# A change to a kernel

A Trainium2 kernel in Tile for eight cores. Each change is traced through the code before it is run; then its result is given, and at the end why.

## The inputs

From the reference program:

~~~python
kernel_name = 'mk_xattn_ffn_d2_seqx_r8_916309'
~~~

The reference program's inputs, by name, type and shape, before any split over the cores:

~~~text
x: bfloat16 [32, 64, 128]
ctx_1024: bfloat16 [32, 64, 128]
L0_xattn_Wq: bfloat16 [128, 128]
L0_xattn_bq: bfloat16 [128]
L0_xattn_Wk: bfloat16 [128, 128]
L0_xattn_bk: bfloat16 [128]
L0_xattn_Wv: bfloat16 [128, 128]
L0_xattn_bv: bfloat16 [128]
L0_xattn_Wo: bfloat16 [128, 128]
L0_xattn_bo: bfloat16 [128]
L0_ffn_w_gate: bfloat16 [128, 8]
L0_ffn_w_g: bfloat16 [8, 128, 176]
L0_ffn_w_u: bfloat16 [8, 128, 176]
L0_ffn_w_d: bfloat16 [8, 176, 128]
L1_xattn_Wq: bfloat16 [128, 128]
L1_xattn_bq: bfloat16 [128]
L1_xattn_Wk: bfloat16 [128, 128]
L1_xattn_bk: bfloat16 [128]
L1_xattn_Wv: bfloat16 [128, 128]
L1_xattn_bv: bfloat16 [128]
L1_xattn_Wo: bfloat16 [128, 128]
L1_xattn_bo: bfloat16 [128]
L1_ffn_gate_w: bfloat16 [128, 8]
L1_ffn_W1: bfloat16 [8, 128, 512]
L1_ffn_b1: bfloat16 [8, 512]
L1_ffn_W2: bfloat16 [8, 512, 128]
L1_ffn_b2: bfloat16 [8, 128]
~~~

## The kernel

This version passes the check below. Lines that stand in the diff are not repeated here, as marked.

~~~python
# ... lines 1 to 3 stand in the diff
ACT = mybir.ActivationFunctionType
ALU = mybir.AluOpType
AX = mybir.AxisListType
BF = mybir.dt.bfloat16
F16 = mybir.dt.float16
F32 = mybir.dt.float32
U32 = mybir.dt.uint32
EPS = 1e-5
def input_shard_spec():
    eight = ("core_a", "core_b", "hbm")
    return {"x": (eight, None, None), "ctx_1024": (eight, None, None)}
def _consts():
    p = np.arange(128)
    ident = np.eye(128, dtype=np.float16)
    mv = np.zeros((128, 2, 32), np.float16)
# ... lines 19 to 322 stand in the diff
~~~

## The check

Each version is built for the chip and then run in the instruction-level simulator with its race detector on. The run must end, and the outputs must be finite and agree with the reference within bounds. A version can fail by a data race, a semaphore race, a deadlock, NaN or inf, wrong values, a read of memory that it has not written, or a refusal by the build. The simulator fills memory that was never written with NaN and refuses most reads of bytes that still belong to an earlier tile. Tile gives a tile its slot at its first write; tiles of one tag take their slots in the order in which the code first writes them, while other ready work may be reordered; a deadlock over slots is found when the kernel is built.

## Change 1, to the kernel above

~~~diff
--- before.py
+++ after.py
@@ -1,3 +1,4 @@
+import contextlib
 import numpy as np
 import concourse.bass as bass
 from concourse import mybir
@@ -19,304 +20,314 @@
     for i in range(2):
         for c in range(32):
             mv[:, i, c] = (c // 8) == 2 * i + p // 64
-    c16 = np.concatenate([ident, mv.reshape(128, 64)], axis=1)
-    m4 = np.zeros((128, 4), np.float32)
+    m4 = np.zeros((128, 4), np.float16)
     for j in range(4):
-        m4[:, j] = ((p // 8) % 4 == j) / np.sqrt(8.0)
-    iota = np.tile(np.arange(8, dtype=np.float32), (128, 1))
-    c32 = np.concatenate([m4, iota, np.eye(128, dtype=np.float32)], axis=1)
-    return np.ascontiguousarray(c16), np.ascontiguousarray(c32)
+        m4[:, j] = (p // 8) % 4 == j
+    return np.ascontiguousarray(np.concatenate([ident, mv.reshape(128, 64), m4], axis=1))
 def kernel(tc, ins, outs):
     nc = tc.nc
-    c16_np, c32_np = _consts()
-    c16_d = nc.inline_tensor(c16_np, name="c16")
-    c32_d = nc.inline_tensor(c32_np, name="c32")
+    c16_d = nc.inline_tensor(_consts(), name="c16")
     out = outs[0]
     NC0, NC1 = 11, 32
-    import contextlib
+    RS8 = float(1.0 / np.sqrt(8.0))
     with contextlib.ExitStack() as es:
         cp = es.enter_context(tc.sbuf_pool(name="cp", bufs=1))
         wk = es.enter_context(tc.sbuf_pool(name="wk", bufs=2))
-        hp_ = es.enter_context(tc.sbuf_pool(name="hp", bufs=3))
+        hp_ = es.enter_context(tc.sbuf_pool(name="hp", bufs=4))
         pres = es.enter_context(tc.psum_pool(name="pres", bufs=1))
-        pmisc = es.enter_context(tc.psum_pool(name="pmisc", bufs=1))
+        big_ = es.enter_context(tc.psum_pool(name="pbig", bufs=6))
+        def big(shape, dt, name):
+            return big_.tile(shape, dt, name=name, tag="big")
+        nc.scalar.preload_act_table_set("natural_log_exp_and_others")
         x_sb = cp.tile([128, 2, 128], BF, name="x_sb")
         ctx_sb = cp.tile([128, 2, 128], BF, name="ctx_sb")
-        c16 = cp.tile([128, 192], F16, name="c16t")
-        c32 = cp.tile([128, 140], F32, name="c32t")
+        c16 = cp.tile([128, 196], F16, name="c16t")
         wn = [cp.tile([128, 4, 128], BF, name=f"wn{l}") for l in range(2)]
-        tokview = lambda a: a.rearrange("b s d -> (b s) d").rearrange("(t p) d -> p t d", p=128)
-        nc.sync.dma_start(out=x_sb[:], in_=tokview(ins["x"]))
-        nc.scalar.dma_start(out=c16[:], in_=c16_d[:, :])
-        nc.sync.dma_start(out=ctx_sb[:], in_=tokview(ins["ctx_1024"]))
-        for l in range(2):
-            for i, n in enumerate(("Wk", "Wq", "Wv", "Wo")):
-                nc.sync.dma_start(out=wn[l][:, i, :], in_=ins[f"L{l}_xattn_{n}"][:, :])
-            if l == 0:
-                nc.scalar.dma_start(out=c32[:], in_=c32_d[:, :])
-        vec = cp.tile([128, 6], BF, name="vec")
+        vec = [cp.tile([128, 3], BF, name=f"vec{l}") for l in range(2)]
         rows = [cp.tile([1, 128], BF, name=f"bo{l}") for l in range(2)]
-        with nc.allow_non_contiguous_dma(reason="bias columns"):
-            for l in range(2):
-                for i, n in enumerate(("bk", "bq", "bv")):
-                    nc.scalar.dma_start(out=vec[:, 3 * l + i:3 * l + i + 1],
-                                        in_=ins[f"L{l}_xattn_{n}"].rearrange("(p o) -> p o", o=1))
-                nc.scalar.dma_start(out=rows[l][:], in_=ins[f"L{l}_xattn_bo"].rearrange("(o d) -> o d", o=1))
         wgate = [cp.tile([128, 8], BF, name=f"wgate{l}") for l in range(2)]
-        nc.scalar.dma_start(out=wgate[0][:], in_=ins["L0_ffn_w_gate"][:, :])
-        nc.scalar.dma_start(out=wgate[1][:], in_=ins["L1_ffn_gate_w"][:, :])
         gbc = cp.tile([128, 8], BF, name="gbc")
-        nc.scalar.dma_start(out=gbc[:], in_=ins["L1_ffn_gate_w"][127:128, :].to_broadcast([128, 8]))
         wg = cp.tile([128, 8, 176], BF, name="wg")
         wu = cp.tile([128, 8, 176], BF, name="wu")
         wd = cp.tile([128, NC0, 128], BF, name="wd")
-        nc.sync.dma_start(out=wg[:], in_=ins["L0_ffn_w_g"].rearrange("e d m -> d e m"))
-        nc.sync.dma_start(out=wu[:], in_=ins["L0_ffn_w_u"].rearrange("e d m -> d e m"))
-        nc.sync.dma_start(out=wd[:], in_=ins["L0_ffn_w_d"].rearrange("e m d -> (e m) d").rearrange("(p c) d -> p c d", p=128))
         w1 = cp.tile([128, 8, 512], BF, name="w1")
         w1b = cp.tile([128, 8, 512], BF, name="w1b")
         w1e = cp.tile([128, 8, 512], BF, name="w1e")
         w2 = cp.tile([128, NC1, 128], BF, name="w2")
-        b2r = cp.tile([128, 128], BF, name="b2r")
+        b2s = cp.tile([128, 128], BF, name="b2s")
+        nc.gpsimd.memset(b2s[:], 0.0)
+        ones_row = cp.tile([1, 128], BF, name="ones_row")
+        nc.gpsimd.memset(ones_row[:], 1.0)
+        mhalf = cp.tile([128, 1], F32, name="mhalf")
+        nc.gpsimd.memset(mhalf[:], -0.5)
+        tokview = lambda a: a.rearrange("b s d -> (b s) d").rearrange("(t p) d -> p t d", p=128)
+        ld = nc.sync.dma_start
+        def ld_w(l, i, n):
+            ld(out=wn[l][:, i, :], in_=ins[f"L{l}_xattn_{n}"][:, :])
+        def ld_v(l, i, n):
+            with nc.allow_non_contiguous_dma(reason="bias column"):
+                ld(out=vec[l][:, i:i + 1], in_=ins[f"L{l}_xattn_{n}"].rearrange("(p o) -> p o", o=1))
+        ld(out=x_sb[:], in_=tokview(ins["x"]))
+        ld(out=c16[:], in_=c16_d[:, :])
+        ld(out=ctx_sb[:], in_=tokview(ins["ctx_1024"]))
+        ld_w(0, 0, "Wk")
+        ld_w(0, 1, "Wq")
+        ld_v(0, 0, "bk")
+        ld_v(0, 1, "bq")
+        ld_w(0, 2, "Wv")
+        ld_w(0, 3, "Wo")
+        ld(out=wgate[0][:], in_=ins["L0_ffn_w_gate"][:, :])
+        ld(out=wg[:], in_=ins["L0_ffn_w_g"].rearrange("e d m -> d e m"))
+        ld_v(0, 2, "bv")
+        ld(out=rows[0][:], in_=ins["L0_xattn_bo"].rearrange("(o d) -> o d", o=1))
+        ld(out=wu[:], in_=ins["L0_ffn_w_u"].rearrange("e d m -> d e m"))
+        ld(out=wd[:], in_=ins["L0_ffn_w_d"].rearrange("e m d -> (e m) d").rearrange("(p c) d -> p c d", p=128))
+        for i, n in enumerate(("Wk", "Wq", "Wv", "Wo")):
+            ld_w(1, i, n)
+        for i, n in enumerate(("bk", "bq", "bv")):
+            ld_v(1, i, n)
+        ld(out=rows[1][:], in_=ins["L1_xattn_bo"].rearrange("(o d) -> o d", o=1))
         W1 = ins["L1_ffn_W1"]
-        nc.sync.dma_start(out=w1[:], in_=W1.rearrange("e d f -> d e f"))
-        for e in range(8):
-            nc.sync.dma_start(out=w1b[:, e, :], in_=W1[e, 127:128, :].to_broadcast([128, 512]))
-        nc.sync.dma_start(out=w1e[127:128, :, :], in_=ins["L1_ffn_b1"].rearrange("(o e) f -> o e f", o=1))
-        nc.sync.dma_start(out=w2[:], in_=ins["L1_ffn_W2"].rearrange("e m d -> (e m) d").rearrange("(p c) d -> p c d", p=128))
-        for e in range(8):
-            nc.sync.dma_start(out=b2r[16 * e:16 * e + 16, :], in_=ins["L1_ffn_b2"][e:e + 1, :].to_broadcast([16, 128]))
+        for q in range(2):
+            ld(out=w1[:, 4 * q:4 * q + 4, :], in_=W1[4 * q:4 * q + 4].rearrange("e d f -> d e f"))
+            ld(out=w1b[:, 4 * q:4 * q + 4, :],
+               in_=W1[4 * q:4 * q + 4, 127:128, :].rearrange("e o f -> o e f").to_broadcast([128, 4, 512]))
+        ld(out=w1e[127:128, :, :], in_=ins["L1_ffn_b1"].rearrange("(o e) f -> o e f", o=1))
+        ld(out=wgate[1][:], in_=ins["L1_ffn_gate_w"][:, :])
+        ld(out=gbc[:], in_=ins["L1_ffn_gate_w"][127:128, :].to_broadcast([128, 8]))
+        ld(out=b2s[0:128:16, :], in_=ins["L1_ffn_b2"][:, :])
+        ld(out=w2[:], in_=ins["L1_ffn_W2"].rearrange("e m d -> (e m) d").rearrange("(p c) d -> p c d", p=128))
         ident = c16[:, 0:128]
         mv = c16[:, 128:192].rearrange("p (i c) -> p i c", i=2)
-        m4 = c32[:, 0:4]
-        iota = c32[:, 4:12]
-        id32 = c32[:, 12:140]
-        ones_row = cp.tile([1, 128], BF, name="ones_row")
-        nc.vector.memset(ones_row[:], 1.0)
-        b2s = cp.tile([128, 128], BF, name="b2s")
-        nc.gpsimd.tensor_scalar(out=b2s[:], in0=b2r[:], scalar1=1.0 / 16.0, scalar2=1.0, op0=ALU.mult, op1=ALU.mult)
-        for q in range(4):
-            nc.gpsimd.tensor_sub(out=w1e[0:127, 2 * q:2 * q + 2, :], in0=w1[0:127, 2 * q:2 * q + 2, :],
-                                 in1=w1b[0:127, 2 * q:2 * q + 2, :])
-        wgf = [cp.tile([128, 8], F32, name=f"wgf{l}") for l in range(2)]
-        nc.gpsimd.tensor_copy(out=wgf[0][:], in_=wgate[0][:])
-        nc.gpsimd.tensor_sub(out=wgf[1][:], in0=wgate[1][:], in1=gbc[:])
-        vecf = cp.tile([128, 6], F32, name="vecf")
-        nc.vector.tensor_copy(out=vecf[:], in_=vec[:])
-        xres = pres.tile([128, 2, 256], F32, name="xres")
+        m4 = cp.tile([128, 4], F32, name="m4")
+        nc.vector.tensor_copy(out=m4[:], in_=c16[:, 192:196])
+        id32 = cp.tile([128, 128], F32, name="id32")
+        nc.gpsimd.tensor_copy(out=id32[:], in_=ident)
+        v4 = [cp.tile([128, 16, 2, 32], F16, name=f"v4_{l}") for l in range(2)]
+        for l in range(2):
+            nc.gpsimd.memset(v4[l][:], 0.0)
+        k4 = [cp.tile([128, 4, 4, 64], F16, name=f"k4_{l}") for l in range(2)]
+        wT = [cp.tile([128, 4, 128], BF, name=f"wT{l}") for l in range(2)]
+        vecf = [cp.tile([128, 2], F32, name=f"vecf{l}") for l in range(2)]
+        bkm = [cp.tile([128, 4], F32, name=f"bkm{l}") for l in range(2)]
+        for l in range(2):
+            nc.gpsimd.tensor_copy(out=vecf[l][:], in_=vec[l][:, 0:2])
+            nc.gpsimd.tensor_scalar(out=bkm[l][:], in0=m4[:], scalar1=vecf[l][:, 0:1], scalar2=1.0,
+                                    op0=ALU.mult, op1=ALU.mult)
+        xres = [pres.tile([128, 512], F32, name=f"xres{t}") for t in range(2)]
         def res(t):
-            return xres[:, t, 0:128]
+            return xres[t][:, 0:128]
         def acc(t, lhsT, rhs, start=False):
             nc.tensor.matmul(res(t), lhsT=lhsT, rhs=rhs, start=start, stop=True, skip_group_check=True)
-        for t in range(2):
-            acc(t, ident, x_sb[:, t, :], start=(t == 0))
         def layernorm(src, xn, ncol):
-            st = wk.tile([128, 2, 6], F32, name="st")
-            ag = wk.tile([128, 2, 2], F32, name="ag")
-            rstd = wk.tile([128, 2], F32, name="rstd")
-            lnv = wk.tile([128, 2], F32, name="lnv")
-            for t in range(2):
-                nc.vector.bn_stats(out=st[:, t, :], in_=src(t))
-            for t in range(2):
-                nc.vector.bn_aggr(out=ag[:, t, :], in_=st[:, t, :])
-            ve = wk.tile([128, 2], F32, name="ve")
-            nc.vector.tensor_scalar_add(out=ve[:], in0=ag[:, :, 1], scalar1=EPS)
-            nc.scalar.activation(out=lnv[:], in_=ve[:], func=ACT.Ln)
-            nc.scalar.activation(out=rstd[:], in_=lnv[:], func=ACT.Exp, scale=-0.5)
-            for t in range(2):
-                nc.vector.tensor_scalar(out=xn[:, t, 0:ncol], in0=src(t)[:, 0:ncol], scalar1=ag[:, t, 0:1],
-                                        scalar2=rstd[:, t:t + 1], op0=ALU.subtract, op1=ALU.mult)
-        def kv_prep(l, pool, tag):
-            wT = cp.tile([128, 4, 128], BF, name=f"wT{l}")
-            pw = pool.tile([128, 4, 128], F32, name="pw", tag=tag)
-            for i in range(4):
-                nc.tensor.matmul(pw[:, i, :], lhsT=wn[l][:, i, :], rhs=ident, start=True, stop=True)
-            nc.vector.tensor_copy(out=wT[:], in_=pw[:])
-            pk = pool.tile([128, 256], F32, name="pk", tag=tag)
-            nc.tensor.matmul(pk[:], lhsT=wT[:, 0, :], rhs=ctxT[:], start=True, stop=True)
-            k4 = cp.tile([128, 4, 4, 64], F16, name=f"k4_{l}")
+            st = wk.tile([128, 6], F32, name="st")
+            ag = wk.tile([128, 2], F32, name="ag")
+            rstd = wk.tile([128, 1], F32, name="rstd")
+            nc.vector.bn_stats(out=st[:], in_=src)
+            nc.vector.bn_aggr(out=ag[:], in_=st[:])
+            ve = wk.tile([128, 1], F32, name="ve")
+            nc.vector.tensor_scalar_add(out=ve[:], in0=ag[:, 1:2], scalar1=EPS)
+            nc.gpsimd.tensor_tensor(out=rstd[:], in0=ve[:], in1=mhalf[:], op=ALU.pow)
+            nc.vector.tensor_scalar(out=xn[:, 0:ncol], in0=src[:, 0:ncol], scalar1=ag[:, 0:1], scalar2=rstd[:],
+                                    op0=ALU.subtract, op1=ALU.mult)
+        def w_prep(l, a, eng):
+            pw = big([128, 2, 128], F32, "pw")
+            for i in range(2):
+                nc.tensor.matmul(pw[:, i, :], lhsT=wn[l][:, 2 * a + i, :], rhs=ident, start=True, stop=True)
+            eng(out=wT[l][:, 2 * a:2 * a + 2, :], in_=pw[:])
+        def k_prep(l, engs):
+            pk = big([128, 256], F32, "pk")
+            nc.tensor.matmul(pk[:], lhsT=wT[l][:, 0, :], rhs=ctxT[:], start=True, stop=True)
+            pkv = pk[:].rearrange("p (b k) -> p b k", b=4)
             for j in range(4):
-                nc.vector.tensor_scalar(out=k4[:, :, j, :], in0=pk[:].rearrange("p (b k) -> p b k", b=4),
-                                        scalar1=vecf[:, 3 * l:3 * l + 1], scalar2=m4[:, j:j + 1],
-                                        op0=ALU.add, op1=ALU.mult)
-            pv = pool.tile([128, 4, 128], F32, name="pv", tag=tag)
+                if engs[j] == "A":
+                    nc.scalar.activation(out=k4[l][:, :, j, :], in_=pkv, func=ACT.Identity, scale=m4[:, j:j + 1],
+                                         bias=bkm[l][:, j:j + 1])
+                else:
+                    nc.vector.tensor_scalar(out=k4[l][:, :, j, :], in0=pkv, scalar1=m4[:, j:j + 1],
+                                            scalar2=bkm[l][:, j:j + 1], op0=ALU.mult, op1=ALU.add)
+        def v_prep(l, engs):
+            pv = big([128, 4, 128], F32, "pv")
             for b in range(4):
-                nc.tensor.matmul(pv[:, b, :], lhsT=ctxT2[:, b, :, :], rhs=wT[:, 2, :], start=True, stop=True)
-            v4 = cp.tile([128, 16, 2, 32], F16, name=f"v4_{l}")
-            nc.vector.tensor_tensor(out=v4[:], in0=pv[:].rearrange("p b (g c) -> p (b g) c", g=4).unsqueeze(2).to_broadcast([128, 16, 2, 32]),
-                                    in1=mv.unsqueeze(1).to_broadcast([128, 16, 2, 32]), op=ALU.mult)
-            return wT, k4, v4
-        def attention(l, src, wT, k4, v4, big):
-            xn = wk.tile([128, 2, 128], F16, name="xn")
+                nc.tensor.matmul(pv[:, b, :], lhsT=ctxT2[:, b, :, :], rhs=wT[l][:, 2, :], start=True, stop=True)
+            for i in range(2):
+                for u in range(2):
+                    c = 8 * (2 * i + u)
+                    eng = nc.scalar.copy if engs[2 * i + u] == "A" else nc.vector.tensor_copy
+                    eng(out=v4[l][64 * u:64 * u + 64, :, i, c:c + 8],
+                        in_=pv[64 * u:64 * u + 64].rearrange("p b (g c) -> p (b g) c", g=4)[:, :, c:c + 8])
+        def attention(l, t, src):
+            xn = wk.tile([128, 128], F16, name="xn")
             layernorm(src, xn, 128)
-            pt = big.tile([128, 2, 128], F16, name="pt", tag="big")
-            for t in range(2):
-                nc.tensor.transpose(pt[:, t, :], xn[:, t, :], ident)
-            xnT = wk.tile([128, 256], F16, name="xnT")
-            nc.vector.tensor_copy(out=xnT[:], in_=pt[:].rearrange("p t d -> p (t d)"))
-            pq = big.tile([128, 256], F32, name="pq", tag="big")
-            nc.tensor.matmul(pq[:], lhsT=wT[:, 1, :], rhs=xnT[:], start=True, stop=True)
-            qT = wk.tile([128, 256], F16, name="qT")
-            nc.vector.tensor_scalar_add(out=qT[:], in0=pq[:], scalar1=vecf[:, 3 * l + 1:3 * l + 2])
-            S = [big.tile([128, 2, 4, 64], F32, name="S", tag="big") for g in range(4)]
-            for g in range(4):
-                for b in range(4):
-                    P, b2 = b // 2, b % 2
-                    nc.tensor.matmul(S[g][64 * b2:64 * b2 + 64, P, :, :], lhsT=qT[32 * g:32 * g + 32, 64 * b:64 * b + 64],
-                                     rhs=k4[32 * g:32 * g + 32, b, :, :], start=True, stop=True)
-            nm = wk.tile([128, 4, 2, 4], F16, name="nm")
-            p = wk.tile([128, 8, 256], F16, name="p")
-            for g in range(4):
-                nc.vector.tensor_reduce(out=nm[:, g, :, :], in_=S[g][:], axis=AX.X, op=ALU.max, negate=True)
-                ST = big.tile([128, 2, 256], F32, name="ST", tag="big")
+            pt = big([128, 128], F16, "pt")
+            nc.tensor.transpose(pt[:], xn[:], ident)
+            xnT = wk.tile([128, 128], F16, name="xnTa")
+            nc.vector.tensor_copy(out=xnT[:], in_=pt[:])
+            pq = big([128, 128], F32, "pq")
+            nc.tensor.matmul(pq[:], lhsT=wT[l][:, 1, :], rhs=xnT[:], start=True, stop=True)
+            qT = wk.tile([128, 128], F16, name="qT")
+            nc.vector.tensor_scalar_add(out=qT[:], in0=pq[:], scalar1=vecf[l][:, 1:2])
+            nm = wk.tile([128, 2, 8], F16, name="nm")
+            p = wk.tile([128, 8, 128], F16, name="p")
+            for gp in range(2):
+                S = big([128, 2, 4, 64], F32, "S")
+                for g2 in range(2):
+                    g = 2 * gp + g2
+                    for b2 in range(2):
+                        nc.tensor.matmul(S[64 * b2:64 * b2 + 64, g2, :, :],
+                                         lhsT=qT[32 * g:32 * g + 32, 64 * b2:64 * b2 + 64],
+                                         rhs=k4[l][32 * g:32 * g + 32, 2 * t + b2, :, :], start=True, stop=True)
+                nc.vector.tensor_reduce(out=nm[:, gp, :], in_=S[:].rearrange("p g j k -> p (g j) k"), axis=AX.X,
+                                        op=ALU.max, negate=True)
+                ST = big([128, 2, 2, 128], F32, "ST")
                 first = True
-                for i in range(2):
-                    for b in range(4):
-                        nc.tensor.matmul(ST[:, i, 64 * b:64 * b + 64], lhsT=k4[32 * g:32 * g + 32, b, 2 * i:2 * i + 2, :],
-                                         rhs=qT[32 * g:32 * g + 32, 64 * b:64 * b + 64], start=first, stop=False,
-                                         skip_group_check=True)
-                        first = False
-                for i in range(2):
-                    for P in range(2):
+                for g2 in range(2):
+                    g = 2 * gp + g2
+                    for i in range(2):
+                        for b2 in range(2):
+                            nc.tensor.matmul(ST[:, g2, i, 64 * b2:64 * b2 + 64],
+                                             lhsT=k4[l][32 * g:32 * g + 32, 2 * t + b2, 2 * i:2 * i + 2, :],
+                                             rhs=qT[32 * g:32 * g + 32, 64 * b2:64 * b2 + 64], start=first, stop=False,
+                                             skip_group_check=True)
+                            first = False
+                for g2 in range(2):
+                    for i in range(2):
                         for u in range(2):
-                            nc.tensor.matmul(ST[64 * u:64 * u + 64, i, 128 * P:128 * P + 128],
-                                             lhsT=nm[:, g, P, 2 * i + u:2 * i + u + 1].to_broadcast([128, 64]),
+                            c = 4 * g2 + 2 * i + u
+                            nc.tensor.matmul(ST[64 * u:64 * u + 64, g2, i, :],
+                                             lhsT=nm[:, gp, c:c + 1].to_broadcast([128, 64]),
                                              rhs=ident, start=False, stop=True, skip_group_check=True)
-                nc.scalar.activation(out=p[:, 2 * g:2 * g + 2, :], in_=ST[:], func=ACT.Exp)
-            od = big.tile([128, 2, 256], F32, name="od", tag="big")
+                nc.scalar.activation(out=p[:, 4 * gp:4 * gp + 4, :], in_=ST[:].rearrange("p g i q -> p (g i) q"),
+                                     func=ACT.Exp, scale=RS8)
+            od = big([128, 2, 128], F32, "od")
             for g in range(4):
                 for i in range(2):
                     h = 2 * g + i
                     nc.tensor.matmul(od[32 * g:32 * g + 32, 1, :], lhsT=mv[:, i, :], rhs=p[:, h, :], start=(i == 0),
                                      stop=(i == 1), skip_group_check=True)
-                for b in range(4):
+                for b2 in range(2):
                     for i in range(2):
                         h = 2 * g + i
-                        nc.tensor.matmul(od[32 * g:32 * g + 32, 0, 64 * b:64 * b + 64], lhsT=v4[:, 4 * b + g, i, :],
-                                         rhs=p[:, h, 64 * b:64 * b + 64], start=False, stop=(i == 1), skip_group_check=True)
-            lnd = wk.tile([128, 256], F32, name="lnd")
-            rd = wk.tile([128, 256], F32, name="rd")
+                        nc.tensor.matmul(od[32 * g:32 * g + 32, 0, 64 * b2:64 * b2 + 64],
+                                         lhsT=v4[l][:, 4 * (2 * t + b2) + g, i, :],
+                                         rhs=p[:, h, 64 * b2:64 * b2 + 64], start=False, stop=(i == 1), skip_group_check=True)
+            lnd = wk.tile([128, 128], F32, name="lnd")
+            rd = wk.tile([128, 128], F32, name="rd")
             nc.scalar.activation(out=lnd[:], in_=od[:, 1, :], func=ACT.Ln)
             nc.scalar.activation(out=rd[:], in_=lnd[:], func=ACT.Exp, scale=-1.0)
-            oT = wk.tile([128, 256], F16, name="oT")
+            oT = wk.tile([128, 128], F16, name="oT")
             nc.vector.tensor_tensor(out=oT[:], in0=od[:, 0, :], in1=rd[:], op=ALU.mult)
-            for t in range(2):
-                acc(t, ones_row[:], rows[l][:])
-                acc(t, vec[:, 3 * l + 2:3 * l + 3].to_broadcast([128, 128]), wT[:, 3, :])
-            for t in range(2):
-                acc(t, oT[:, 128 * t:128 * t + 128], wT[:, 3, :])
-        def route(xnT32, wgt, pool, tag):
-            lg = pool.tile([128, 2, 8], F32, name="lg", tag=tag)
-            for t in range(2):
-                nc.tensor.matmul(lg[:, t, :], lhsT=xnT32[:, 128 * t:128 * t + 128], rhs=wgt[:], start=True, stop=True)
-            lgs = wk.tile([128, 2, 8], F32, name="lgs")
-            nc.vector.tensor_copy(out=lgs[:], in_=lg[:])
-            mx = wk.tile([128, 2, 8], F32, name="mx")
-            ix = wk.tile([128, 2, 8], U32, name="ix")
-            ixf = wk.tile([128, 2, 2], F32, name="ixf")
-            for t in range(2):
-                nc.vector.max(out=mx[:, t, :], in_=lgs[:, t, :])
-                nc.vector.max_index(out=ix[:, t, :], in_max=mx[:, t, :], in_values=lgs[:, t, :])
-            nc.vector.tensor_copy(out=ixf[:], in_=ix[:, :, 0:2])
-            d = wk.tile([128, 2], F32, name="d")
-            nc.vector.tensor_sub(out=d[:], in0=mx[:, :, 0], in1=mx[:, :, 1])
-            th = wk.tile([128, 2], F32, name="th")
-            nc.scalar.activation(out=th[:], in_=d[:], func=ACT.Tanh, scale=0.5)
-            gg = wk.tile([128, 2, 2], F32, name="gg")
-            nc.vector.tensor_scalar(out=gg[:, :, 0], in0=th[:], scalar1=0.5, scalar2=0.5, op0=ALU.mult, op1=ALU.add)
-            nc.vector.tensor_scalar(out=gg[:, :, 1], in0=th[:], scalar1=-0.5, scalar2=0.5, op0=ALU.mult, op1=ALU.add)
-            oh = wk.tile([128, 2, 2, 8], F32, name="oh")
-            for t in range(2):
-                for k in range(2):
-                    nc.vector.tensor_scalar(out=oh[:, t, k, :], in0=iota, scalar1=ixf[:, t, k:k + 1], scalar2=gg[:, t, k:k + 1],
-                                            op0=ALU.is_equal, op1=ALU.mult)
-            gr = wk.tile([128, 2, 8, 16], F16, name="gr")
-            nc.vector.tensor_tensor(out=gr[:], in0=oh[:, :, 0, :].unsqueeze(3).to_broadcast([128, 2, 8, 16]),
-                                    in1=oh[:, :, 1, :].unsqueeze(3).to_broadcast([128, 2, 8, 16]), op=ALU.add)
-            pg = pool.tile([128, 2, 128], F32, name="pg", tag=tag)
-            for t in range(2):
-                nc.tensor.matmul(pg[:, t, :], lhsT=gr[:, t, :, :], rhs=ident, start=True, stop=True)
-            G = wk.tile([128, 256], BF, name="G")
-            nc.vector.tensor_copy(out=G[:], in_=pg[:].rearrange("p t d -> p (t d)"))
+            acc(t, ones_row[:], rows[l][:])
+            acc(t, vec[l][:, 2:3].to_broadcast([128, 128]), wT[l][:, 3, :])
+            acc(t, oT[:], wT[l][:, 3, :])
+        def route(xnT_r, wgt):
+            lg = big([128, 8], F32, "lg")
+            nc.tensor.matmul(lg[:], lhsT=xnT_r, rhs=wgt, start=True, stop=True)
+            mx = wk.tile([128, 8], F32, name="mx")
+            nc.vector.max(out=mx[:], in_=lg[:])
+            nb = wk.tile([128, 1], F32, name="nb")
+            nc.vector.tensor_scalar(out=nb[:], in0=mx[:, 0:1], scalar1=mx[:, 1:2], scalar2=-0.5, op0=ALU.add, op1=ALU.mult)
+            th = wk.tile([128, 8], F32, name="th")
+            nc.scalar.activation(out=th[:], in_=lg[:], func=ACT.Tanh, bias=nb[:])
+            hm = wk.tile([128, 8], F32, name="hm")
+            nc.vector.tensor_scalar(out=hm[:], in0=lg[:], scalar1=mx[:, 1:2], scalar2=0.5, op0=ALU.is_ge, op1=ALU.mult)
+            gr = wk.tile([128, 8, 16], F16, name="gr")
+            nc.vector.scalar_tensor_tensor(out=gr[:], in0=th[:].unsqueeze(2).to_broadcast([128, 8, 16]), scalar=1.0,
+                                           in1=hm[:].unsqueeze(2).to_broadcast([128, 8, 16]), op0=ALU.add, op1=ALU.mult)
+            pg = big([128, 128], F32, "pg")
+            nc.tensor.matmul(pg[:], lhsT=gr[:], rhs=ident, start=True, stop=True)
+            G = wk.tile([128, 128], BF, name="G")
+            nc.vector.tensor_copy(out=G[:], in_=pg[:])
             return G
-        def ffn_in(ncol):
-            xn = wk.tile([128, 2, 128], F32, name="xn32")
-            if ncol < 128:
-                nc.vector.memset(xn[:, :, 127:128], 1.0)
-            layernorm(res, xn, ncol)
-            pt = pmisc.tile([128, 2, 128], F32, name="pt32", tag="misc")
-            for t in range(2):
-                nc.tensor.transpose(pt[:, t, :], xn[:, t, :], id32)
-            xnT = wk.tile([128, 256], F16, name="xnT")
-            nc.vector.tensor_copy(out=xnT[:], in_=pt[:].rearrange("p t d -> p (t d)"))
-            xnT32 = wk.tile([128, 256], F32, name="xnT32")
-            nc.scalar.copy(out=xnT32[:], in_=pt[:].rearrange("p t d -> p (t d)"))
-            return xnT, xnT32
         def bc(G, n):
-            return G[:].unsqueeze(1).to_broadcast([128, n, 256])
-        with tc.psum_pool(name="pa0", bufs=6) as big:
-            pc = big.tile([128, 2, 128], F32, name="pc", tag="big")
-            for t in range(2):
-                nc.tensor.matmul(pc[:, t, :], lhsT=ctx_sb[:, t, :], rhs=ident, start=True, stop=True)
-            ctxT = cp.tile([128, 256], BF, name="ctxT")
-            nc.vector.tensor_copy(out=ctxT[:], in_=pc[:].rearrange("p t d -> p (t d)"))
-            ctxT2 = cp.tile([128, 4, 2, 64], BF, name="ctxT2")
-            nc.gpsimd.tensor_copy(out=ctxT2[:], in_=ctxT[:].rearrange("p (b k) -> p b k", b=4).unsqueeze(2).to_broadcast([128, 4, 2, 64]))
-            kv0 = kv_prep(0, big, "big")
-            attention(0, lambda t: x_sb[:, t, :], *kv0, big)
-        kv1 = kv_prep(1, pmisc, "misc")
-        with tc.psum_pool(name="pf0", bufs=3) as big:
-            xnT, xnT32 = ffn_in(128)
+            return G[:].unsqueeze(1).to_broadcast([128, n, 128])
+        def ffn0(t):
+            xn = wk.tile([128, 128], F32, name="xn32")
+            layernorm(res(t), xn, 128)
+            pt = big([128, 128], F32, "pt32")
+            nc.tensor.transpose(pt[:], xn[:], id32[:])
+            xnT = wk.tile([128, 128], F16, name="xnT")
+            xnT32 = wk.tile([128, 128], F32, name="xnT32")
+            nc.vector.tensor_copy(out=xnT32[:], in_=pt[:])
+            nc.scalar.copy(out=xnT[:], in_=pt[:])
+            G = route(xnT32[:], wgf[0][:])
             wgv = wg[:].rearrange("p e m -> p (e m)").rearrange("p (q c) -> p c q", c=NC0)
             wuv = wu[:].rearrange("p e m -> p (e m)").rearrange("p (q c) -> p c q", c=NC0)
-            G = None
             for c0 in range(0, NC0, 4):
                 n = min(4, NC0 - c0)
-                pg_ = big.tile([128, 4, 256], F32, name="pg_", tag="big")
-                pu_ = big.tile([128, 4, 256], F32, name="pu_", tag="big")
+                pg_ = big([128, 4, 128], F32, "pg_")
+                pu_ = big([128, 4, 128], F32, "pu_")
                 for c in range(n):
                     nc.tensor.matmul(pg_[:, c, :], lhsT=wgv[:, c0 + c, :], rhs=xnT[:], start=True, stop=True)
                 for c in range(n):
                     nc.tensor.matmul(pu_[:, c, :], lhsT=wuv[:, c0 + c, :], rhs=xnT[:], start=True, stop=True)
-                if G is None:
-                    G = route(xnT32, wgf[0], pmisc, "misc")
-                s = hp_.tile([128, 4, 256], BF, name="s")
+                s = hp_.tile([128, 4, 128], BF, name="s")
                 nc.scalar.activation(out=s[:, 0:n, :], in_=pg_[:, 0:n, :], func=ACT.Silu)
-                sg = hp_.tile([128, 4, 256], BF, name="sg")
-                nc.gpsimd.tensor_mul(out=sg[:, 0:n, :], in0=s[:, 0:n, :], in1=bc(G, n))
-                h = hp_.tile([128, 4, 256], BF, name="h")
-                nc.vector.tensor_mul(out=h[:, 0:n, :], in0=sg[:, 0:n, :], in1=pu_[:, 0:n, :])
+                su = hp_.tile([128, 4, 128], BF, name="su")
+                nc.vector.tensor_mul(out=su[:, 0:n, :], in0=s[:, 0:n, :], in1=pu_[:, 0:n, :])
+                h = hp_.tile([128, 4, 128], BF, name="h")
+                nc.vector.tensor_mul(out=h[:, 0:n, :], in0=su[:, 0:n, :], in1=bc(G, n))
                 for c in range(n):
-                    for t in range(2):
-                        acc(t, h[:, c, 128 * t:128 * t + 128], wd[:, c0 + c, :])
-        with tc.psum_pool(name="pa1", bufs=6) as big:
-            attention(1, res, *kv1, big)
-        with tc.psum_pool(name="pf1", bufs=3) as big:
-            xnT, xnT32 = ffn_in(127)
+                    acc(t, h[:, c, :], wd[:, c0 + c, :])
+        def ffn1(t):
+            xn = wk.tile([128, 128], F16, name="xn1")
+            nc.gpsimd.memset(xn[:, 127:128], 1.0)
+            layernorm(res(t), xn, 127)
+            pt = big([128, 128], F16, "pt1")
+            nc.tensor.transpose(pt[:], xn[:], ident)
+            xnT = wk.tile([128, 128], F16, name="xnT1")
+            nc.vector.tensor_copy(out=xnT[:], in_=pt[:])
+            G = route(xnT[:], wgf[1][:])
             w1v = w1e[:].rearrange("p e m -> p (e m)").rearrange("p (q c) -> p c q", c=NC1)
-            G = None
+            acc(t, G[:], b2s[:])
             for c0 in range(0, NC1, 4):
-                pz = big.tile([128, 4, 256], F32, name="pz", tag="big")
+                pz = big([128, 4, 128], F32, "pz")
                 for c in range(4):
                     nc.tensor.matmul(pz[:, c, :], lhsT=w1v[:, c0 + c, :], rhs=xnT[:], start=True, stop=True)
-                if G is None:
-                    G = route(xnT32, wgf[1], pmisc, "misc")
-                    for t in range(2):
-                        acc(t, G[:, 128 * t:128 * t + 128], b2s[:])
-                a = hp_.tile([128, 4, 256], BF, name="a")
+                a = hp_.tile([128, 4, 128], BF, name="a")
                 nc.scalar.activation(out=a[:], in_=pz[:], func=ACT.Gelu)
-                h = hp_.tile([128, 4, 256], BF, name="h")
+                h = hp_.tile([128, 4, 128], BF, name="h1")
                 nc.vector.tensor_mul(out=h[:], in0=a[:], in1=bc(G, 4))
                 for c in range(4):
-                    for t in range(2):
-                        acc(t, h[:, c, 128 * t:128 * t + 128], w2[:, c0 + c, :])
-        y = cp.tile([128, 256], BF, name="y")
-        every = cp.tile([128, 8, 256], BF, name="every")
+                    acc(t, h[:, c, :], w2[:, c0 + c, :])
+        pc = big([128, 2, 128], F32, "pc")
         for t in range(2):
-            nc.vector.tensor_copy(out=y[:, 128 * t:128 * t + 128], in_=res(t))
-        with tc.collective(replica_groups=[list(range(8))], shared_outs=[every[:]], sems=1) as cc:
-            (recv,) = cc.sems
-            cc.remote_dma_broadcast_einops(every[:], y[:], remote_sem=recv, repeat="R p f -> S p R f")
-            cc.wait_inc(recv, 16, acquire=[every[:]])
-        nc.sync.dma_start(out=out.rearrange("b s d -> (b s) d").rearrange("(r t p) d -> p r t d", r=8, p=128),
-                          in_=every[:].rearrange("p r (t d) -> p r t d", t=2))
+            nc.tensor.matmul(pc[:, t, :], lhsT=ctx_sb[:, t, :], rhs=ident, start=True, stop=True)
+        ctxT = cp.tile([128, 256], BF, name="ctxT")
+        nc.scalar.copy(out=ctxT[:], in_=pc[:].rearrange("p t d -> p (t d)"))
+        ctxT2 = cp.tile([128, 4, 2, 64], BF, name="ctxT2")
+        nc.gpsimd.tensor_copy(out=ctxT2[:], in_=ctxT[:].rearrange("p (b k) -> p b k", b=4).unsqueeze(2).to_broadcast([128, 4, 2, 64]))
+        w_prep(0, 0, nc.vector.tensor_copy)
+        k_prep(0, "VAVA")
+        for t in range(2):
+            acc(t, ident, x_sb[:, t, :], start=True)
+        w_prep(0, 1, nc.scalar.copy)
+        v_prep(0, "AAAA")
+        attention(0, 0, x_sb[:, 0, :])
+        attention(0, 1, x_sb[:, 1, :])
+        wgf = [cp.tile([128, 8], F32, name="wgf0"), cp.tile([128, 8], F16, name="wgf1")]
+        nc.gpsimd.tensor_copy(out=wgf[0][:], in_=wgate[0][:])
+        nc.gpsimd.tensor_sub(out=wgf[1][:], in0=wgate[1][:], in1=gbc[:])
+        for q in range(8):
+            nc.gpsimd.tensor_sub(out=w1e[0:127, q:q + 1, :], in0=w1[0:127, q:q + 1, :], in1=w1b[0:127, q:q + 1, :])
+        ffn0(0)
+        ffn0(1)
+        w_prep(1, 0, nc.scalar.copy)
+        w_prep(1, 1, nc.scalar.copy)
+        k_prep(1, "AAAA")
+        v_prep(1, "AAAA")
+        attention(1, 0, res(0))
+        attention(1, 1, res(1))
+        ffn1(0)
+        ffn1(1)
+        ov = out.rearrange("b s d -> (b s) d").rearrange("(r t p) d -> t p r d", r=8, p=128)
+        ys = [cp.tile([128, 128], BF, name=f"y{t}") for t in range(2)]
+        evs = [cp.tile([128, 8, 128], BF, name=f"every{t}") for t in range(2)]
+        for t in range(2):
+            nc.vector.tensor_copy(out=ys[t][:], in_=res(t))
+        for t in range(2):
+            with tc.collective(replica_groups=[list(range(8))], shared_outs=[evs[t][:]], sems=1) as cc:
+                (recv,) = cc.sems
+                cc.remote_dma_broadcast_einops(evs[t][:], ys[t][:], remote_sem=recv, repeat="R p f -> S p R f")
+                cc.wait_inc(recv, 16, acquire=[evs[t][:]])
+            nc.sync.dma_start(out=ov[t], in_=evs[t][:])
~~~

### Trace

1. The diff, hunk by hunk.
 - Constants: one F16 array `c16` of 196 columns; `m4` becomes 0/1 and `RS8` moves into the Exp.
 - Pools: `pres` holds two `[128, 512]` F32 tiles; one pool `big_`, tag "big", has 6 bufs.
 - Loads: all on `nc.sync`; `b2s` is a memset plus a DMA to partitions 0, 16, ..., 112.
 - `layernorm`: one t at a time, `ALU.pow` on GpSimd.
 - `kv_prep`: split into `w_prep`, `k_prep` and `v_prep`; `v4` is zeroed, then filled in blocks.
 - `attention`: per t; S and ST hold two groups g.
 - `route`: tanh gate on all eight logits, with no index search.
 - FFNs: per t; layer 1 routes in F16.
 - Output: two collectives, `every0` and `every1`.

2. PSUM space. Each `xres` tile is 512*4 = 2048 bytes, one bank. The six "big" slots take one bank each: S is 2*4*64*4 = 2048, ST 2*2*128*4 = 2048, pz 4*128*4 = 2048. That is 2 + 6 = 8 banks, exactly the number present.

3. Can the single tag deadlock? In code order, `attention` writes pt, pq, S, ST, S, ST, od. S is freed by the `tensor_reduce`, whose result `nm` is all the later ST needs; ST is freed by the Exp. `ffn0` holds pg_ until `s` and pu_ until `su`; no reader of an old tile needs a tile more than six later. Before the first pg_, the G chain frees lg (read by max, tanh and the hm compare) and then pg. `hp_` tags s, su, h, a, h1 each have 4 slots, and their last readers precede reuse. No cycle appears.

4. Residual accumulation. `acc(t, ident, x_sb[:, t, :], start=True)` now starts both t. Would the second start clear the first group's bits? They lie in different banks, and a start clears one bank, as the Trainium skill's PSUM page puts it. Later adds use start=False on set bits, so they accumulate.

5. Constants and loads. `m4` F32 is copied from `c16[:, 192:196]`, and 128 + 64 + 4 = 196. `id32` is copied from `ident` before `ffn0`. `b2s` is zeroed, then row 16e receives b2[e]; G row 16e + r holds gate e, so `acc(t, G[:], b2s[:])` sums gate_e*b2_e once. The old 1/16 scaling over 16 copies gave the same. `w1b` is loaded in halves q = 0 and 1, `[1, 4, 512]` broadcast to 128 partitions; both quarters of `w1` are likewise covered. `w1e` row 127 comes from b1, and rows 0 to 126 from eight subtractions before `ffn1`.

6. K path. `bkm` = m4*bk, and k4 = pk*m4 + bkm = m4*(pk + bk). For j = 0 and 2 under "VAVA" VectorE does this, for 1 and 3 ScalarE; both have one PSUM input and F32 pointer scalars. The lost 1/sqrt(8) returns as `scale=RS8` on ST, which already holds S - max. The row maximum is unscaled too, so the softmax agrees.

7. V path. For i = 0, u = 1: c = 8, partitions 64 to 127, columns 8:16. The old mask was `(c // 8) == 2 * i + p // 64`, also 1 there. For i = 1, u = 1: c = 24, columns 24:32, the last block. Everything else in `v4` is zero from the memset, so no unwritten byte is read.

8. Attention indices. For gp = 1, g2 = 1, i = 1, u = 0: c = 4 + 2 = 6, matching `(g j)` with j = 2i + u = 2. p slot 4*gp + 2*g2 + i = 7 = 2g + i for g = 3. v4 index 4*(2t + b2) + g, with t = 1, b2 = 1, g = 3, is 15, the last of 16. ST starts once with M = 128, clearing its bank on all four quadrants; the other products find clear bits and overwrite, and the `nm` matmuls then add.

9. Row tiles. Now S and ST take products from lhsT partitions 32g for two g, so rows 0-31 and then rows 32-63 write one bank; formerly each g had its own S and ST. Is that a bank conflict? The Trainium skill's PSUM page warns that two TensorE writes from different row tiles of one tiling mode into one bank and quadrant raise a collision. Consecutive case: g = 0, b2 = 1 writes S partitions 64-127, then g = 1, b2 = 0 writes 0-63, a different quadrant pair; but g = 0, b2 = 0 two places earlier shares its quadrants. In ST the step from g2 = 0 to g2 = 1 is adjacent with M = 128. No line orders these beyond the TensorE queue. The TensorE page has matmuls start and complete in program order, yet tiles with different row groups run concurrently, so the hazard on silicon stays open. The printed lines do not show whether the simulator's detector treats two same-engine writes to disjoint columns as a conflict. The addresses do not overlap, and the ordered accumulation gives right values.

10. LayerNorm. ve^-0.5 is taken with `ve` and `mhalf` both `[128, 1]` F32 in SBUF on GpSimd, so no PSUM reaches GpSimd. The Trainium skill does not say whether that engine takes pow. `ag[:, 0:1]` and `rstd` are both F32.

11. Routing. nb = -(m0 + m1)/2; at the top logit tanh((m0 - m1)/2), so (th + 1)*0.5 = sigmoid(m0 - m1), and the second gets its complement; `is_ge` against mx[:, 1:2] zeroes the rest. The same `lg` bytes feed the max and the compare. Layer 1's F16 logits add rounding of about 2^-11 per term, on top of bf16 activations that already disturb the layer-1 input. A near-tie could swap experts for a rare token; the printed lines give no bound to judge that.

12. FFN and names. `wgf`, `ctxT` and `ctxT2` are assigned before the calls that read them. `su` = s*pu_ has one PSUM operand; GpSimd no longer touches h. The last c0 in `ffn0` is 8 with n = 3, sliced `0:n`. `xn1` column 127 is set by memset, with 0:127 written by `layernorm`.

13. Output. `ov[t]` is [p, r, d], matching `evs[t]` [128, 8, 128]. Each collective names its own buffer, its own `recv` and a wait of 16 with acquire before the store. Whether `recv` is one physical semaphore in both is not printed, so no fault can be drawn from it.

14. Weighing. Arithmetic, slots, banks and initialization close. The riskiest access is the two row tiles sharing the S and ST banks; disjoint columns and TensorE's in-order matmuls are what speak for it, while a conflict report is the main alternative. Next comes F16 routing. The forecast is a pass, with moderate confidence.

Verdict before the run: it passes the check (chance of passing: 62 in 100).

### Result

The version failed with a data race.

~~~text
concourse.bass_interp.WorkerRaceCondition: Worker process crashed during simulation: 1 (exit code 1), 2 (exit code 1), 4 (exit code 1), 5 (exit code 1), 6 (exit code 1), 7 (exit code 1), 8 (exit code 1)
Worker 1 raised bass_rust.PsumBankConflict: PSUM bank conflict (core 0): PE WRITE(S_241) and the earlier PE WRITE(S_241) both use PSUM bank 7, partitions 0-31, and nothing orders them: the earlier instruction is PE instruction #40 and engine PE is only synchronized with PE instructions through #38. PSUM collision: two Tensor Engine matmuls from different row tiles (stationary operands at SBUF partitions 0 and 32, tiling mode 32x64) write the same PSUM bank quadrant (partitions 0-63 and 0-63) without ordering. The PE array runs different row tiles of one tiling mode concurrently; on trn2 this i [cut]
Prior Instruction I-242 :  PE Matmult wait:S[Activation_88]>=8 out=[dt.float32@S_241_set:[[512, 64], [1, 256]]] in=[dt.float16@k4_0_175_set:[[1024, 32], [1, 256]], dt.float16@qT_237_set:[[128, 32], [1, 64]]] start_tensor_calc=True stop_tensor_calc=True tile_size=(32, 64) tile_position=(0, 0) ldweights=False  layer=timed_kernel
Current Instruction I-244 :  PE Matmult out=[dt.float32@S_241_set+256:[[512, 64], [1, 256]]] in=[dt.float16@k4_0_175_set+32768:[[1024, 32], [1, 256]], dt.float16@qT_237_set+4096:[[128, 32], [1, 64]]] start_tensor_calc=True stop_tensor_calc=True tile_size=(32, 64) tile_position=(32, 0) ldweights=False  layer=timed_kernel
Prior Instruction Traceback:
File "kernel.py", line 306, in kernel
attention(0, 0, x_sb[:, 0, :])
File "kernel.py", line 177, in attention
nc.tensor.matmul(S[64 * b2:64 * b2 + 64, g2, :, :],
~~~

## Trying a fix

Step 9 found this: I-242 (g = 0) and I-244 (g = 1), row tiles 0 and 32, both write `S_241`, bank 7, in the shared quadrants; the message is cut. The repair gives each g its own S and, for the same slip, its own ST.

~~~diff
--- before.py
+++ after.py
@@ -168,36 +168,29 @@
             qT = wk.tile([128, 128], F16, name="qT")
             nc.vector.tensor_scalar_add(out=qT[:], in0=pq[:], scalar1=vecf[l][:, 1:2])
-            nm = wk.tile([128, 2, 8], F16, name="nm")
+            nm = wk.tile([128, 4, 4], F16, name="nm")
             p = wk.tile([128, 8, 128], F16, name="p")
-            for gp in range(2):
-                S = big([128, 2, 4, 64], F32, "S")
-                for g2 in range(2):
-                    g = 2 * gp + g2
+            for g in range(4):
+                S = big([128, 4, 64], F32, "S")
+                for b2 in range(2):
+                    nc.tensor.matmul(S[64 * b2:64 * b2 + 64, :, :],
+                                     lhsT=qT[32 * g:32 * g + 32, 64 * b2:64 * b2 + 64],
+                                     rhs=k4[l][32 * g:32 * g + 32, 2 * t + b2, :, :], start=True, stop=True)
+                nc.vector.tensor_reduce(out=nm[:, g, :], in_=S[:], axis=AX.X, op=ALU.max, negate=True)
+                ST = big([128, 2, 128], F32, "ST")
+                first = True
+                for i in range(2):
                     for b2 in range(2):
-                        nc.tensor.matmul(S[64 * b2:64 * b2 + 64, g2, :, :],
-                                         lhsT=qT[32 * g:32 * g + 32, 64 * b2:64 * b2 + 64],
-                                         rhs=k4[l][32 * g:32 * g + 32, 2 * t + b2, :, :], start=True, stop=True)
-                nc.vector.tensor_reduce(out=nm[:, gp, :], in_=S[:].rearrange("p g j k -> p (g j) k"), axis=AX.X,
-                                        op=ALU.max, negate=True)
-                ST = big([128, 2, 2, 128], F32, "ST")
-                first = True
-                for g2 in range(2):
-                    g = 2 * gp + g2
-                    for i in range(2):
-                        for b2 in range(2):
-                            nc.tensor.matmul(ST[:, g2, i, 64 * b2:64 * b2 + 64],
-                                             lhsT=k4[l][32 * g:32 * g + 32, 2 * t + b2, 2 * i:2 * i + 2, :],
-                                             rhs=qT[32 * g:32 * g + 32, 64 * b2:64 * b2 + 64], start=first, stop=False,
-                                             skip_group_check=True)
-                            first = False
-                for g2 in range(2):
-                    for i in range(2):
-                        for u in range(2):
-                            c = 4 * g2 + 2 * i + u
-                            nc.tensor.matmul(ST[64 * u:64 * u + 64, g2, i, :],
-                                             lhsT=nm[:, gp, c:c + 1].to_broadcast([128, 64]),
-                                             rhs=ident, start=False, stop=True, skip_group_check=True)
-                nc.scalar.activation(out=p[:, 4 * gp:4 * gp + 4, :], in_=ST[:].rearrange("p g i q -> p (g i) q"),
-                                     func=ACT.Exp, scale=RS8)
+                        nc.tensor.matmul(ST[:, i, 64 * b2:64 * b2 + 64],
+                                         lhsT=k4[l][32 * g:32 * g + 32, 2 * t + b2, 2 * i:2 * i + 2, :],
+                                         rhs=qT[32 * g:32 * g + 32, 64 * b2:64 * b2 + 64], start=first, stop=False,
+                                         skip_group_check=True)
+                        first = False
+                for i in range(2):
+                    for u in range(2):
+                        c = 2 * i + u
+                        nc.tensor.matmul(ST[64 * u:64 * u + 64, i, :],
+                                         lhsT=nm[:, g, c:c + 1].to_broadcast([128, 64]),
+                                         rhs=ident, start=False, stop=True, skip_group_check=True)
+                nc.scalar.activation(out=p[:, 2 * g:2 * g + 2, :], in_=ST[:], func=ACT.Exp, scale=RS8)
             od = big([128, 2, 128], F32, "od")
             for g in range(4):
~~~

Each S and ST now takes 32-row products from one g only, as in the passing kernel, and a reused slot waits for its reader. `attention` writes 11 "big" tiles through the same 6 banks, each freed by its reduce or Exp, so no slot cycle appears. The p slots 2g + i are unchanged. What remains is what the first fault may have hidden: layer 1's F16 routing and the two collectives at the end. Chance of passing: 72 in 100.

The patched version passed the check.

The pass confirms that one S and one ST per g remove the reported conflict; it was not run on a chip. The patch cures the fault, since the 32-row products in any one S or ST tile now all come from a single row tile, and a reused bank waits for its reader. It gives up the two-group packing: four reduces and four Exps of ST per call, not two of each. The ST hunk was not tested alone. In the forecast, "each freed by its reduce or Exp" is false for pt, pq and od, which other instructions read.

## Why change 1 failed

Different row tiles of one tiling mode may not write one PSUM bank and quadrant at the same time, and software must order them; the message and the PSUM page both say so. Before the change, a separate S and ST for each g protected these lines. A chip would be harmed too: that page reports error 1004, or silently wrong sums at one or two columns.

The trace in hindsight. Step 9 went wrong in its conclusion. It found the pair and the rule, then let them go because "The addresses do not overlap, and the ordered accumulation gives right values." The PSUM page makes bank and quadrant the unit, and its measured collisions between two engines include disjoint columns; the run reports the same for two row tiles. Starting and completing in program order does not separate row tiles that run concurrently.

Step 14 ranked this hazard as the riskiest access yet forecast a pass. Its "banks" close as a count, not as to who shares one, and the disjoint columns and in-order matmuls it cites do not speak for the sharing.

Step 9's remark on ST was sound as a suspicion: there `g2 = 0` and `g2 = 1` also share a bank, a second likely conflict that the run did not reach. Two slips did not bear on the forecast: the parts of `w1` that step 5 calls quarters are halves, and in step 12 GpSimd formerly wrote `sg`, not `h`. The F16 routing of step 11 stays in the patched version, which passed.

To carry over. When a change packs results of several row groups into one PSUM tile, list the stationary start partition and output quadrants of each matmul; different row tiles of one tiling mode in one bank and quadrant need an ordering beyond the TensorE queue, even on disjoint columns.
